# A change to a kernel

A Trainium2 kernel in raw Bass. Each change is traced through the code before it is run; then its result is given, and at the end why.

## The inputs

The reference program's inputs, by name, type and shape:

~~~text
L0_attn_a_x: float32 [16, 512, 128]
L0_attn_a_W_in: float32 [128, 512]
L0_attn_a_conv_w: float32 [4, 1, 256]
L0_attn_a_conv_b: float32 [256]
L0_attn_a_W_x: float32 [256, 96]
L0_attn_a_W_dt: float32 [64, 256]
L0_attn_a_b_dt: float32 [256]
L0_attn_a_A_log: float32 [256, 16]
L0_attn_a_D: float32 [256]
L0_attn_a_W_out: float32 [256, 128]
L0_attn_b_Wq: float32 [256, 128]
L0_attn_b_Wk: float32 [256, 128]
L0_attn_b_Wv: float32 [512, 128]
L0_attn_b_Wa: float32 [8, 128]
L0_attn_b_A_log: float32 [8]
L0_attn_b_dt_bias: float32 [8]
L0_attn_b_q_conv_w: float32 [256, 1, 4]
L0_attn_b_k_conv_w: float32 [256, 1, 4]
L0_attn_b_v_conv_w: float32 [512, 1, 4]
L0_attn_b_Wg: float32 [512, 128]
L0_attn_b_Wo: float32 [128, 512]
L0_attn_b_o_norm_w: float32 [64]
L0_ffn_gamma1: float32 [128]
L0_ffn_Wq: float32 [128, 128]
L0_ffn_bq: float32 [128]
L0_ffn_Wdown: float32 [128, 64]
L0_ffn_bdown: float32 [64]
L0_ffn_Wup: float32 [64, 256]
L0_ffn_bup: float32 [256]
L0_ffn_Wo: float32 [128, 128]
L0_ffn_bo: float32 [128]
L0_ffn_gamma2: float32 [128]
L0_ffn_Wg: float32 [128, 8]
L0_ffn_bg: float32 [8]
L0_ffn_We: float32 [8, 128, 128]
~~~

## The kernel

This version passes the check below. Parts that the changes do not touch are left out, as marked.

~~~python
import concourse.bass as bass
from concourse import mybir
from contextlib import ExitStack, contextmanager
F32 = mybir.dt.float32
BF16 = mybir.dt.bfloat16
ALU = mybir.AluOpType
ACT = mybir.ActivationFunctionType
AXX = mybir.AxisListType.X
P = 128
B = 16
T = 512
DM = 128
NT = T // P
LN_EPS = 1e-5
CH = 256
CT = CH // P
ST = 16
RK = 64
TAPS = 4
PAD = TAPS - 1
# ... lines 21 to 23 left out
EX = 8
RMS_EPS = 1e-6
RH = 8
RN = 32
RV = 64
HH = 2
J = RH // HH
# ... lines 31 to 38 left out
class Batch:
    def __init__(self, i, c):
        self.i, self.c, self.slot = i, c, c % 2
    def index(self):
        return self.i * 2 + self.c
    def count(self, per=1, k=None):
        return self.i * (2 * per) + self.c * per + (per if k is None else k)
    def slot_count(self, per):
        return self.i * per + (self.c // 2 + 1) * per
    def near(self, d):
        return Batch(self.i, self.c + d)
class Chain:
    def __init__(self, eng, sem, per=0):
        self.eng, self.sem, self.per, self.i, self.n = eng, sem, per, 0, 0
    def round(self, i):
        self.i, self.n = i, 0
    def __call__(self, ins):
        self.n += 1
        ins.then_inc(self.sem, 1)
        self.eng.wait_ge(self.sem, self.i.count(self.per, self.n) if isinstance(self.i, Batch) else self.i * self.per + self.n)
    def end(self):
        assert self.n == self.per, self.n
def alloc(nc, ctx, tag=""):
    def sb(name, shape, dt=F32):
        return ctx.enter_context(nc.sbuf_tensor(tag + name, shape, dt))
    def sem(name):
        return nc.alloc_semaphore(tag + name)
# ... lines 66 to 70 left out
def bc(ap, *shape):
    return ap.broadcast_to(list(shape))
# ... lines 73 to 76 left out
    for tb in range(NT):
        last = nc.vector.bn_stats(stats[:, tb, :], src[:, tb, :])
    link(last)
    nc.vector.memset(stats[:, NT, :], 0.0)
    for tb in range(NT):
        last = nc.vector.bn_aggr(mv[:, tb, :], stats[:, tb, :])
    link(last)
def power(pool, dst, src, exponent):
    return pool.tensor_tensor(dst, src, exponent, ALU.pow)
def normalise(nc, src, dst, mv, rstd):
    for tb in range(NT):
        last = nc.vector.tensor_scalar(dst[:, tb, :], src[:, tb, :], mv[:, tb, 0:1], rstd[:, tb:tb + 1],
                                       ALU.subtract, ALU.mult)
    return last
def rows(x, b):
    return x[b].rearrange("(n p) d -> p n d", p=P)
def state_space(nc, x_in, x_out, w):
    RA, RB, RS, RP, RC = 4, 3, 4, 4, 3
    NK = ST * CT
    with layer_scope(nc) as ctx:
        sb, sem = alloc(nc, ctx)
# ... lines 98 to 109 left out
        ident = sb("ss_ident", [P, P])
        pick = sb("ss_pick", [96, 2 * ST, P], BF16)
        xt = sb("ss_xt", [P, NT, DM])
        xn = sb("ss_xn", [P, NT, DM])
# ... lines 114 to 118 left out
        minus_half = sb("ss_minus_half", [P, NT])
        zT = sb("ss_zT", [P, PAD + T])
# ... lines 121 to 123 left out
        eg = sb("ss_eg", [P, CT, T])
# ... lines 125 to 138 left out
        ps = ctx.enter_context(nc.psum_tensor("ss_ps", [P, 8, 512], F32))
        weights_in, ident_ready, taps_ready = sem("ss_weights_in"), sem("ss_ident_ready"), sem("ss_taps_ready")
        a_exp, pool_step, dve_step = sem("ss_a_exp"), sem("ss_pool_step"), sem("ss_dve_step")
        x_loaded, z_ready, zT_ps, zT_ready = sem("ss_x_loaded"), sem("ss_z_ready"), sem("ss_zT_ps"), sem("ss_zT_ready")
        h_ps, gate_ps, u_ready, eh_ready = sem("ss_h_ps"), sem("ss_gate_ps"), sem("ss_u_ready"), sem("ss_eh_ready")
        eg_ready, h_ready, gate_ready = sem("ss_eg_ready"), sem("ss_h_ready"), sem("ss_gate_ready")
# ... lines 145 to 149 left out
        yT_ready, out_ps, xn_ready, stored = sem("ss_yT_ready"), sem("ss_out_ps"), sem("ss_xn_ready"), sem("ss_stored")
# ... lines 151 to 193 left out
        def _(act):
            act.wait_ge(weights_in, NW * 16)
            act.activation(a_neg[:, :, :], a_log[:, :, :], ACT.Exp).then_inc(a_exp, 1)
            with act.Fori(0, B) as i:
# ... lines 198 to 210 left out
                for n in range(ST):
                    for ct in range(CT):
# ... lines 213 to 215 left out
                        act.activation(dA[:, k % RA, :], dt[:, ct, :], ACT.Exp,
                                       scale=a_neg[:, ct, n:n + 1]).then_inc(dA_ready, 1)
# ... lines 218 to 361 left out
def pipelined(eng, body):
    first = Batch(0, 0)
    body(None, None, first)
    body(None, first, first.near(1))
    with eng.Fori(0, B // 2 - 1) as i:
        for c in (1, 2):
            n = Batch(i, c)
            body(n.near(-1), n, n.near(1))
    last = Batch(0, B - 1)
    body(last.near(-1), last, None)
    body(last, None, None)
def feed_forward(nc, tag, x_in, x_out, w):
# ... lines 374 to 376 left out
    with layer_scope(nc) as ctx:
        sb, sem = alloc(nc, ctx, tag)
        ident = sb("ident", [P, P])
        wq, wdown = sb("wq", [P, DM]), sb("wdown", [P, LAT])
        wup = sb("wup", [LAT, 2 * DM])
        wo, wg, we = sb("wo", [P, DM]), sb("wg", [P, EX]), sb("we", [P, EX, DM])
        g1, g2, bdown = sb("g1", [P, 1]), sb("g2", [P, 1]), sb("bdown", [LAT, 1])
        b_q, b_up, bo, bg = sb("b_q", [P, DM]), sb("b_up", [P, 2 * DM]), sb("bo", [P, DM]), sb("bg", [P, EX])
        minus_half = sb("minus_half", [P, NT])
        xt, xc, z, zb = sb("xt", [P, 2, NT, DM]), sb("xc", [P, 2, NT, DM]), sb("z", [P, NT, DM]), sb("zb", [P, 2, NT, DM])
# ... lines 387 to 397 left out
        mix, comb, xn = sb("mix", [P, 2, EX, DM]), sb("comb", [P, NT, DM]), sb("xn", [P, NT, DM])
        ps = ctx.enter_context(nc.psum_tensor(tag + "ps", [P, 8, 512], F32))
        weights_in, pool_step, consts_ready = sem("weights_in"), sem("pool_step"), sem("consts_ready")
# ... lines 401 to 405 left out
        qk_ready, s_ps, s_ready, p_ready, pv_ready = sem("qk_ready"), sem("s_ps"), sem("s_ready"), sem("p_ready"), sem("pv_ready")
        o_done, attn_ready, attnT_ps, attnT_ready = sem("o_done"), sem("attn_ready"), sem("attnT_ps"), sem("attnT_ready")
        wo_ps, ms2_ready, r2_ready, xr_ready = sem("wo_ps"), sem("ms2_ready"), sem("r2_ready"), sem("xr_ready")
        h2_ready, h2T_ps, h2T_ready, lg_ps, lg_ready, eg_ready = sem("h2_ready"), sem("h2T_ps"), sem("h2T_ready"), sem("lg_ps"), sem("lg_ready"), sem("eg_ready")
        gates_ready, ex_ps, mixed, summed, xn_ready, stored = sem("gates_ready"), sem("ex_ps"), sem("mixed"), sem("summed"), sem("xn_ready"), sem("stored")
# ... lines 411 to 448 left out
        def _(pool):
# ... lines 450 to 465 left out
            def body(post, mid, pre):
                if pre:
                    pool.wait_ge(var_ready, pre.count())
                    power(pool, rstd[:, :], var[:, :], minus_half[:, :]).then_inc(rstd_ready, 1)
                if post:
                    pool.wait_ge(ms2_ready, post.count())
                    power(pool, r2[:, :], ms2[:, :], minus_half[:, :]).then_inc(r2_ready, 1)
                if pre:
                    pool.wait_ge(ms_ready, pre.count())
                    power(pool, r1[:, :], ms[:, :], minus_half[:, :]).then_inc(r1_ready, 1)
                if mid:
                    values(mid, 0)
                if pre:
                    pool.wait_ge(z_ready, pre.count())
                    pool.wait_ge(r1_ready, pre.count())
                    pool.tensor_tensor(hn[:, :, :], z[:, :, :], bc(r1[:, :].unsqueeze(2), P, NT, DM),
                                       ALU.mult).then_inc(h_ready, 1)
                if mid:
                    values(mid, 1)
                if post:
                    pool.wait_ge(xc_ready, post.count())
                    pool.tensor_tensor(xr[:, :, :], x1[:, :, :], xc[:, post.slot, :, :], ALU.add).then_inc(xr_ready, 1)
                if pre:
                    pool.tensor_tensor(zb[:, pre.slot, :, :], z[:, :, :], bc(bo[:, :].unsqueeze(1), P, NT, DM),
                                       ALU.add).then_inc(zb_ready, 1)
                if mid:
                    values(mid, 2)
                    values(mid, 3)
            pipelined(pool, body)
        @block.scalar
        def _(act):
# ... lines 497 to 500 left out
            def body(post, mid, pre):
                if post:
                    act.wait_ge(attnT_ps, post.count())
                    act.activation(attnT[:, :], ps[:, TURN, :], ACT.Copy).then_inc(attnT_ready, 1)
                if mid:
                    exponentials(mid, 0)
                    exponentials(mid, 1)
                if post:
                    act.wait_ge(h2T_ps, post.count())
                    act.activation(h2T[:, :], ps[:, TURN, :], ACT.Copy, scale=g2[:, :]).then_inc(h2T_ready, 1)
                    act.wait_ge(lg_ready, post.count())
                    act.activation(lg[:, :, :], lg[:, :, :], ACT.Exp).then_inc(eg_ready, 1)
                if mid:
                    exponentials(mid, 2)
                if pre:
                    act.wait_ge(hT_ps, pre.count())
                    act.activation(hT[:, :], ps[:, KV0, :], ACT.Copy, scale=g1[:, :]).then_inc(hT_ready, 1)
                    if post:
                        act.wait_ge(xr_ready, post.count())
                    act.wait_ge(x_loaded[pre.slot], pre.slot_count(16))
                    act.activation(xc[:, pre.slot, :, :], xt[:, pre.slot, :, :], ACT.Copy).then_inc(xc_ready, 1)
                    act.wait_ge(qd_ps, pre.count())
                    act.activation(down[:, :], ps[0:LAT, KV0 + 1, :], ACT.Identity, bias=bdown[:, :]).then_inc(down_ready, 1)
                if mid:
                    exponentials(mid, 3)
                if post:
                    act.wait_ge(gates_ready, post.count())
                    for tb in range(NT):
                        if tb >= 2:
                            act.wait_ge(summed, post.count(NT, tb - 1))
                        for half in range(2):
                            act.wait_ge(ex_ps, post.count(2 * NT, 2 * tb + half + 1))
                            for e in range(half * HE, (half + 1) * HE):
                                last = act.activation(mix[:, tb % 2, e, :],
                                                      ps[:, EX0 + half, (e % HE) * DM:(e % HE + 1) * DM],
                                                      ACT.Copy, scale=lg[:, tb, e:e + 1])
                            last.then_inc(mixed, 1)
            pipelined(act, body)
        @block.vector
        def _(dve):
# ... lines 541 to 608 left out
            def scaled(n):
                dve.wait_ge(r2_ready, n.count())
                nc.vector.tensor_tensor(h2[:, :, :], x1[:, :, :], bc(r2[:, :].unsqueeze(2), P, NT, DM),
                                        ALU.mult).then_inc(h2_ready, 1)
# ... lines 613 to 619 left out
            def gates(n):
                dve.wait_ge(eg_ready, n.count())
                post_link(nc.vector.tensor_reduce(out=gsum[:, :], in_=lg[:, :, :], op=ALU.add, axis=AXX))
                post_link(nc.vector.reciprocal(gsum[:, :], gsum[:, :]))
                nc.vector.tensor_tensor(lg[:, :, :], lg[:, :, :], bc(gsum[:, :].unsqueeze(2), P, NT, EX),
                                        ALU.mult).then_inc(gates_ready, 1)
            def experts(n, tb):
                dve.wait_ge(mixed, n.count(2 * NT, 2 * tb + 2))
                nc.vector.tensor_reduce(out=comb[:, tb, :], in_=mix[:, tb % 2, :, :].rearrange("p e f -> p f e"),
                                        op=ALU.add, axis=AXX).then_inc(summed, 1)
                if tb == NT - 1:
                    dve.wait_ge(summed, n.count(NT))
                    dve.wait_ge(xr_ready, n.count())
                    dve.wait_ge(stored, n.count(16))
                    nc.vector.tensor_tensor(xn[:, :, :], xr[:, :, :], comb[:, :, :], ALU.add).then_inc(xn_ready, 1)
                    post_link.end()
            def body(post, mid, pre):
                if mid:
                    scores(mid, 0)
                    scores(mid, 1)
                if pre:
                    statistics(pre)
                if mid:
                    less_maximum(mid, 0)
                if post:
                    attended(post)
                if mid:
                    scores(mid, 2)
                if pre:
                    normalised(pre, mid)
                if mid:
                    less_maximum(mid, 1)
                if post:
                    scaled(post)
                if mid:
                    weighted(mid, 0)
                    scores(mid, 3)
                if post:
                    logits(post)
                if mid:
                    less_maximum(mid, 2)
                    weighted(mid, 1)
                if post:
                    gates(post)
                if mid:
                    less_maximum(mid, 3)
                if pre:
                    projected(pre)
                if post:
                    experts(post, 0)
                if mid:
                    weighted(mid, 2)
                if post:
                    experts(post, 1)
                    experts(post, 2)
                if mid:
                    weighted(mid, 3)
                if post:
                    experts(post, 3)
            pipelined(dve, body)
        @block.tensor
        def _(pe):
            pe.wait_ge(weights_in, NW * 16)
            pe.wait_ge(consts_ready, 1)
            def scores(n, tb):
                pe.wait_ge(qk_ready, n.count(NT, tb + 1))
                if tb >= 2:
                    pe.wait_ge(s_ready, n.count(NT, tb - 1))
# ... lines 688 to 695 left out
            def body(post, mid, pre):
# ... lines 697 to 703 left out
                if post:
# ... lines 705 to 708 left out
                    last.then_inc(wo_ps, 1)
# ... lines 710 to 722 left out
                if pre:
                    pe.wait_ge(h_ready, pre.count())
# ... lines 725 to 727 left out
                    pe.wait_ge(hT_ready, pre.count())
# ... lines 729 to 733 left out
                    pe.wait_ge(down_ready, pre.count())
# ... lines 735 to 747 left out
def normalised_columns(nc, x_in, zt_d):
    with layer_scope(nc) as ctx:
        sb, sem = alloc(nc, ctx)
        ident, minus_half = sb("nz_ident", [P, P]), sb("nz_minus_half", [P, NT])
        xt, z, zT = sb("nz_xt", [P, 2, NT, DM]), sb("nz_z", [P, NT, DM]), sb("nz_zT", [P, 2, PAD + T])
        stats, mv = sb("nz_stats", [P, NT + 1, 6]), sb("nz_mv", [P, NT, 2])
        var, rstd = sb("nz_var", [P, NT]), sb("nz_rstd", [P, NT])
        ps = ctx.enter_context(nc.psum_tensor("nz_ps", [P, 2, 512], F32))
        pool_step, consts_ready, dve_step = sem("nz_pool_step"), sem("nz_consts_ready"), sem("nz_dve_step")
        x_loaded = [sem("nz_x_loaded0"), sem("nz_x_loaded1")]
        stored = [sem("nz_stored0"), sem("nz_stored1")]
# ... lines 759 to 762 left out
        def _(sp):
            for a in range(2):
                sp.dma_start(xt[:, a, :, :], rows(x_in, a)).then_inc(x_loaded[a], 16)
            with sp.Fori(0, B // 2 - 1) as i:
                for a in range(2):
                    sp.wait_ge(z_ready, i * 2 + a + 1)
                    sp.dma_start(xt[:, a, :, :], rows(x_in, i * 2 + 2 + a)).then_inc(x_loaded[a], 16)
        @block.gpsimd
        def _(pool):
# ... lines 772 to 775 left out
            pool.memset(minus_half[:, :], -0.5).then_inc(consts_ready, 1)
            pool.wait_ge(consts_ready, 1)
            with pool.Fori(0, B) as i:
                pool.wait_ge(var_ready, i + 1)
                power(pool, rstd[:, :], var[:, :], minus_half[:, :]).then_inc(rstd_ready, 1)
        @block.vector
        def _(dve):
            link = Chain(dve, dve_step, 4)
            with dve.Fori(0, B // 2) as i:
                link.round(i)
                for a in range(2):
                    dve.wait_ge(x_loaded[a], i * 16 + 16)
                    norm_statistics(nc, link, xt[:, a, :, :], stats, mv)
                    nc.vector.tensor_scalar(var[:, :], mv[:, :, 1], LN_EPS, None, ALU.add).then_inc(var_ready, 1)
                    dve.wait_ge(rstd_ready, i * 2 + a + 1)
                    dve.wait_ge(zT_ps, i * 2 + a)
                    normalise(nc, xt[:, a, :, :], z, mv, rstd).then_inc(z_ready, 1)
# ... lines 793 to 804 left out
        def _(act):
            act.wait_ge(consts_ready, 1)
            with act.Fori(0, B // 2) as i:
                for a in range(2):
                    act.wait_ge(zT_ps, i * 2 + a + 1)
                    act.wait_ge(stored[a], i * 16)
                    act.activation(zT[:, a, PAD:PAD + T], ps[:, 0, :], ACT.Copy).then_inc(zT_ready, 1)
                    act.wait_ge(zT_ready, i * 2 + a + 1)
                    act.dma_start(zt_d[:, i * 2 + a, :], zT[:, a, :]).then_inc(stored[a], 16)
            for a in range(2):
                act.wait_ge(stored[a], B // 2 * 16)
def projections(nc, zt_d, k_d, q_d, d_d, v_d, w):
    NP = T // PCH
    KD, VD = RH * RN, RH * RV
    VT = P // B
    NV = PCH // VT
    with layer_scope(nc) as ctx:
        sb, sem = alloc(nc, ctx)
# ... lines 823 to 836 left out
        ps = ctx.enter_context(nc.psum_tensor("pr_ps", [P, 8, 512], F32))
        weights_in, pool_step, consts_ready, a_ready, taps_ready = sem("pr_weights_in"), sem("pr_pool_step"), sem("pr_consts_ready"), sem("pr_a_ready"), sem("pr_taps_ready")
        dve_step = sem("pr_dve_step")
# ... lines 840 to 842 left out
        v_ps, v_exp, v_ready, stored = sem("pr_v_ps"), sem("pr_v_exp"), sem("pr_v_ready"), sem("pr_stored")
# ... lines 844 to 847 left out
        def _(sp):
            for dst, src in ((wq[:, :], w["Wq"]), (wk[:, :], w["Wk"]), (wv[:, :], w["Wv"]), (wa[:, :], w["Wa"])):
                sp.dma_start(dst, src).then_inc(weights_in, 16)
            for dst, src, n in ((cq, w["q_conv_w"], KD), (ck, w["k_conv_w"], KD), (cv, w["v_conv_w"], VD)):
                sp.dma_start(dst[:, :, :], bc(src.unsqueeze(0), P, TAPS, n)).then_inc(weights_in, 16)
            for j in range(J):
                sp.dma_start(a_log[RN * j:RN * (j + 1), :], bc(w["A_log"][j:j + 1, :], RN, HH)).then_inc(weights_in, 16)
                sp.dma_start(dt_b[RN * j:RN * (j + 1), :], bc(w["dt_bias"][j:j + 1, :], RN, HH)).then_inc(weights_in, 16)
            with sp.Fori(0, NP) as i:
                sp.wait_ge(z_ready, i)
                sp.dma_start(zb[:, :, :], zt_d[:, :, bass.ds(i * PCH, PAD + PCH)]).then_inc(z_in, 16)
                sp.wait_ge(d_ready, i + 1)
                for c in range(2):
                    sp.dma_start(d_d[i * 2 + c], dec[:, c, :, :, :].rearrange("p h b t -> p (h b t)")).then_inc(stored, 16)
                sp.wait_ge(kq_ready, i * 4 + 4)
                for c in range(2):
                    for a, dst in enumerate((q_d, k_d)):
                        sp.dma_start(dst[i * 2 + c], kq[:, a, c, :, :, :].rearrange("p h b t -> p (h b t)")).then_inc(stored, 16)
                sp.wait_ge(v_ready, i * NV + NV)
                for m in range(NV):
                    for h in range(HH):
                        sp.dma_start(v_d[h, bass.ds(i * PCH + m * VT, VT)].rearrange("t (b j) v -> (t b) (j v)", j=J),
                                     vv[:, m, h * J * RV:(h + 1) * J * RV]).then_inc(stored, 16)
            sp.wait_ge(stored, NP * NST * 16)
            for dst in (k_d, q_d, d_d):
                sp.dma_start(dst[2 * NP:2 * NP + 2], dst[0:2]).then_inc(stored, 16)
            sp.dma_start(v_d[:, T:T + PCH], v_d[:, 0:PCH]).then_inc(stored, 16)
            sp.wait_ge(stored, (NP * NST + 4) * 16)
        @block.gpsimd
        def _(pool):
# ... lines 878 to 882 left out
            pool.affine_select(out=blocks, in_=blocks, compare_op=ALU.is_ge, fill=0.0, base=RN - 1,
                               pattern=[[RN, J], [0, RN]], channel_multiplier=-1).then_inc(consts_ready, 1)
        @block.scalar
        def _(act):
            act.wait_ge(weights_in, NW * 16)
            act.activation(a_exp[:, :], a_log[:, :], ACT.Exp).then_inc(a_ready, 1)
            act.wait_ge(a_ready, 1)
            with act.Fori(0, NP) as i:
                act.wait_ge(z_in, i * 16 + 16)
                act.wait_ge(v_ps, i * NV)
                act.activation(zc[:, :].rearrange("p (t b) -> p b t", b=B), zb[:, :, :], ACT.Copy).then_inc(z_ready, 1)
                act.wait_ge(kq_ps, i + 1)
                act.activation(ex[:, :, :], ps[:, 0:4, :], ACT.Exp, scale=-1.0).then_inc(kq_exp, 1)
                act.wait_ge(du_ready, i + 1)
                act.activation(de[:, :, :], de[:, :, :], ACT.Exp, scale=-1.0).then_inc(de_ready, 1)
                for m in range(NV):
                    act.wait_ge(v_ps, i * NV + m + 1)
                    act.activation(ve[:, m, :], ps[:, 6 + m % 2, :], ACT.Exp, scale=-1.0).then_inc(v_exp, 1)
                act.wait_ge(kq_silu, i + 1)
                act.activation(sq[:, :, :], act_kq[:, :, :], ACT.Square).then_inc(kq_sq, 1)
# ... lines 903 to 905 left out
                act.wait_ge(stored, i * NST * 16)
                for h in range(HH):
                    last = act.activation(dec[:, :, h, :, :].rearrange("p c b t -> p c t b"),
                                          du[:, h, :].rearrange("p (c t b) -> p c t b", b=B, c=2), ACT.Exp,
                                          scale=-1.0)
# ... lines 911 to 914 left out
        def _(dve):
            dve.wait_ge(weights_in, NW * 16)
            for c, m, n in ((cq, wq, KD), (ck, wk, KD), (cv, wv, VD)):
                nc.vector.tensor_tensor(c[:, :, :], c[:, :, :], bc(m[:, :].unsqueeze(1), P, TAPS, n), ALU.mult)
            nc.vector.tensor_copy(wa_rep[:, :, :, :], bc(wa[:, :].rearrange("p (h j) -> p h j", h=HH).unsqueeze(3), P, HH, J, RN)).then_inc(taps_ready, 1)
# ... lines 920 to 922 left out
            with dve.Fori(0, NP) as i:
# ... lines 924 to 928 left out
                nc.vector.scalar_tensor_tensor(out=de[:, :, :], in0=du[:, :, :], scalar=-1.0, in1=du[:, :, :],
                                               op0=ALU.mult, op1=ALU.max).then_inc(du_ready, 1)
# ... lines 931 to 933 left out
                nc.vector.tensor_tensor(act_kq[:, :, :], act_kq[:, :, :], ps[:, 0:4, :], ALU.mult).then_inc(kq_silu, 1)
                for m in range(NV):
# ... lines 936 to 938 left out
                    if m == 0:
                        dve.wait_ge(stored, i * NST * 16)
                    nc.vector.tensor_tensor(vv[:, m, :], ve[:, m, :], ps[:, 6 + m % 2, :], ALU.mult).then_inc(v_ready, 1)
# ... lines 942 to 951 left out
                for a in range(2):
                    for h in range(HH):
                        def by_chunk(t):
                            return t[:, a * HH + h, :].rearrange("p (c t b) -> p c t b", b=B, c=2)
                        nc.vector.tensor_tensor(kq[:, a, :, h, :, :].rearrange("p c b t -> p c t b"),
                                                by_chunk(act_kq), by_chunk(sq), ALU.mult).then_inc(kq_ready, 1)
# ... lines 958 to 960 left out
        def _(pe):
            pe.wait_ge(taps_ready, 1)
            pe.wait_ge(consts_ready, 1)
            pe.wait_ge(weights_in, NW * 16)
            with pe.Fori(0, NP) as i:
# ... lines 966 to 972 left out
                for h in range(HH):
                    last = nc.tensor.matmul(ps[:, 4 + h, :], wa_rep[:, h, :, :].rearrange("p j n -> p (j n)"),
                                            zc[:, PAD * B:(PAD + PCH) * B], start=True, stop=True)
# ... lines 976 to 987 left out
def recurrence(nc, k_d, q_d, d_d, v_d, sq_d):
    SR = 2 * TCH
    NB = SR // BLK
    LD = 16 * (3 + HH)
    with layer_scope(nc) as ctx:
        sb, sem = alloc(nc, ctx)
        kc, qc, dc = sb("rc_kc", [P, 2, G, TCH]), sb("rc_qc", [P, 2, G, TCH]), sb("rc_dc", [P, 2, G, TCH])
        vc = sb("rc_vc", [P, 2, TCH, RV])
        kb, qb = sb("rc_kb", [P, 2, BLK, P]), sb("rc_qb", [P, 2, BLK, P])
        kt = sb("rc_kt", [P, 2, GRP, NC, P])
        state = sb("rc_state", [P, 2, G * RV])
        faded, arg = sb("rc_faded", [P, G * RV]), sb("rc_arg", [P, G * RV])
        delta = sb("rc_delta", [P, 2, CW])
        ring = sb("rc_ring", [P, 2, BLK, CW])
        ident = sb("rc_ident", [P, P])
        neg_head, one_head = sb("rc_neg_head", [P, J]), sb("rc_one_head", [P, J])
        own4, neg_own = sb("rc_own4", [P, NC, CG]), sb("rc_neg_own", [P, CG])
        ps = ctx.enter_context(nc.psum_tensor("rc_ps", [P, 8, 512], F32))
# ... lines 1006 to 1018 left out
        def _(sp):
            def load(par, chunk, t0):
                for dst, src in ((kc, k_d), (qc, q_d), (dc, d_d)):
                    sp.dma_start(dst[:, par, :, :].rearrange("p g t -> p (g t)"), src[chunk]).then_inc(chunk_in[par], 16)
                for h in range(HH):
                    sp.dma_start(vc[h * B * J:(h + 1) * B * J, par, :, :],
# ... lines 1025 to 1027 left out
            with sp.Fori(0, T // SR) as i:
                for blk in range(NB):
                    sp.wait_ge(q_copied, i * SR + (blk + 1) * BLK)
                    for c in range(NC):
                        for g in range(CG):
                            p0 = 32 * c + J * g
                            sp.dma_start(sq_d[p0:p0 + J, bass.ds(i * SR + blk * BLK, BLK), :],
                                         ring[p0:p0 + J, blk % 2, :, g * RV:(g + 1) * RV]).then_inc(ring_out[blk % 2], 16)
# ... lines 1036 to 1043 left out
        def _(pool):
            link = Chain(pool, pool_step)
            link(pool.memset(ident[:, :], 0.0))
            diagonal(pool, link, ident[:, :], 0, [[-1, P]])
            for m, value in ((neg_head, -1.0), (one_head, 1.0)):
                link(pool.memset(m[:, :], value))
                link(pool.affine_select(out=m[:, :], in_=m[:, :], compare_op=ALU.is_ge, fill=0.0, base=0,
                                        pattern=[[-RN, J]], channel_multiplier=1))
                link(pool.affine_select(out=m[:, :], in_=m[:, :], compare_op=ALU.is_ge, fill=0.0, base=RN - 1,
                                        pattern=[[RN, J]], channel_multiplier=-1))
            link(pool.memset(own4[:, :, :], -1.0))
            link(pool.affine_select(out=own4[:, :, :], in_=own4[:, :, :], compare_op=ALU.is_ge, fill=0.0, base=0,
                                    pattern=[[-32, NC], [-J, CG]], channel_multiplier=1))
            link(pool.affine_select(out=own4[:, :, :], in_=own4[:, :, :], compare_op=ALU.is_ge, fill=0.0, base=J - 1,
                                    pattern=[[32, NC], [J, CG]], channel_multiplier=-1))
            pool.memset(kt[:, :, :, :, :], 0.0).then_inc(consts_ready, 1)
            with pool.Fori(0, T // SR) as i:
                for s in range(SR):
# ... lines 1062 to 1064 left out
                    for c in range(NC):
                        pool.wait_ge(state_ready, i * SR * NC + NC * s + c + 1)
                        pool.tensor_tensor(faded[:, cols(c)].rearrange("p (g v) -> p g v", v=RV),
                                           state[:, (s + 1) % 2, cols(c)].rearrange("p (g v) -> p g v", v=RV),
                                           bc(dc[:, par, c * CG:(c + 1) * CG, s % TCH].unsqueeze(2), P, CG, RV),
                                           ALU.mult).then_inc(faded_ready, 1)
        @block.vector
        def _(dve):
            dve.wait_ge(consts_ready, 1)
            nc.vector.tensor_reduce(out=neg_own[:, :], in_=own4[:, :, :].rearrange("p c g -> p g c"), op=ALU.add,
                                    axis=AXX).then_inc(own_ready, 1)
# ... lines 1076 to 1078 left out
            def build(dst, slot, src, half, par, head, done):
                nc.vector.tensor_tensor(
                    dst[:, slot, :, :].rearrange("p t (g j) -> p t g j", j=J),
                    bc(src[:, par, :, half * BLK:(half + 1) * BLK].rearrange("p g t -> p t g").unsqueeze(3), P, BLK, G, J),
                    bc(head[:, :].unsqueeze(1).unsqueeze(1), P, BLK, G, J), ALU.mult).then_inc(done, 1)
# ... lines 1084 to 1086 left out
            with dve.Fori(0, T // SR) as i:
                for s in range(SR):
                    dve.wait_ge(r_ps, i * SR + s + 1)
                    nc.vector.tensor_tensor(delta[:, s % 2, :].rearrange("p (g v) -> p g v", v=RV),
                                            ps[:, RB + s % 2, :].rearrange("p (g v) -> p g v", v=RV),
                                            bc(neg_own[:, :].unsqueeze(2), P, CG, RV), ALU.mult).then_inc(delta_ready, 1)
                    for c in range(NC):
                        dve.wait_ge(up_ps, i * SR * NC + NC * s + c + 1)
                        dve.wait_ge(faded_ready, i * SR * NC + NC * s + c + 1)
                        nc.vector.tensor_tensor(arg[:, cols(c)], faded[:, cols(c)], ps[:, c, :],
                                                ALU.add).then_inc(arg_ready, 1)
# ... lines 1098 to 1107 left out
        def _(act):
            def copy_turned(slot, c0, n):
                for c in range(c0, c0 + n):
                    act.activation(kt[32 * c:32 * c + 32, slot, :, c, :],
                                   ps[32 * c:32 * c + 32, TB, :].rearrange("p (t m) -> p t m", t=GRP),
                                   ACT.Copy).then_inc(kt_copied, 1)
            def copy_answer(i, s):
# ... lines 1115 to 1117 left out
                act.activation(ring[:, s // BLK % 2, s % BLK, :], ps[:, QB, :], ACT.Copy).then_inc(q_copied, 1)
# ... lines 1119 to 1121 left out
            with act.Fori(0, T // SR) as i:
# ... lines 1123 to 1138 left out
        def _(pe):
            def place_values(bank, par, t):
                for c in range(NC):
                    last = nc.tensor.matmul(ps[32 * c:32 * c + 32, bank, :].rearrange("p (g v) -> p g v", v=RV),
                                            ident[:, 32 * c:32 * c + 32], bc(vc[:, par, t, :].unsqueeze(1), P, CG, RV),
                                            start=True, stop=False, skip_group_check=True)
            def turn_keys(slot, first):
                for t in range(GRP):
                    last = nc.tensor.transpose(ps[:, TB, t * P:(t + 1) * P], kb[:, slot, first + t, :], ident[:, :])
# ... lines 1148 to 1161 left out
            with pe.Fori(0, T // SR) as i:
# ... lines 1163 to 1179 left out
                    for c in range(NC):
                        nc.tensor.matmul(ps[:, c, :], kt[:, grp % 2, s % GRP, c, :], delta[:, s % 2, :],
                                         start=True, stop=True).then_inc(up_ps, 1)
                    if s % GRP == 0:
                        n = grp + 1
                        if n % 2 == 0:
                            pe.wait_ge(k_built, i * NB + n // 2 + 1)
                        turn_keys(n // 2 % 2, (n % 2) * GRP)
                    if (s + 1) % TCH == 0:
                        par = (s + 1) // TCH % 2
                        pe.wait_ge(chunk_in[par], i * LD + (2 * LD if par == 0 else LD))
                    place_values(RB + (s + 1) % 2, (s + 1) // TCH % 2, (s + 1) % TCH)
                answer(i, SR - 1)
# ... lines 1193 to 1231 stand in the diff
            link(pool.memset(ident[:, :], 0.0))
# ... lines 1233 to 1308 stand in the diff
    def layer(prefix):
        return {name[len(prefix):]: ap for name, ap in ins.items() if name.startswith(prefix)}
    x1, x2, x3 = (scratch(f"x{n}", [B, T, DM]) for n in (1, 2, 3))
    zt_d = scratch("zt_d", [P, B, PAD + T])
    chunks = T // TCH + 2
    k_d, q_d, d_d = (scratch(n, [chunks, P, G * TCH]) for n in ("k_d", "q_d", "d_d"))
    v_d = scratch("v_d", [HH, T + 2 * TCH, B * J, RV])
    sq_d = scratch("sq_d", [P, T, RV])
    a, b, f = layer("L0_attn_a_"), layer("L0_attn_b_"), layer("L0_ffn_")
    state_space(nc, a["x"], x1, a)
    feed_forward(nc, "f1_", x1, x2, f)
    normalised_columns(nc, x2, zt_d)
    projections(nc, zt_d, k_d, q_d, d_d, v_d, b)
    recurrence(nc, k_d, q_d, d_d, v_d, sq_d)
    outputs(nc, x2, x3, zt_d, sq_d, b)
    feed_forward(nc, "f2_", x3, out, f)
def kernel(**inputs):
    import numpy as _np
    import concourse.bacc as _bacc
# ... lines 1328 to 1334 stand in the diff
    nc = _bacc.Bacc("TRN2", target_bir_lowering=False, num_devices=1)
    arrays, ins = {}, {}
    for name, value in inputs.items():
        a = _np.asarray(value)
        if name in column:
# ... lines 1340 to 1346 stand in the diff
        elif name in taps:
            a = a[:, 0, :].T
        elif name in by_half:
            a = a.reshape(2, 4).T
        a = _np.ascontiguousarray(a)
        arrays[f"in_{name}"] = a
        ins[name] = nc.dram_tensor(f"in_{name}", a.shape, _mybir.dt.from_np(a.dtype), kind="ExternalInput").ap()
    out = nc.dram_tensor("out_x", (16, 512, 128), _mybir.dt.float32, kind="ExternalOutput").ap()
    hybrid(nc, ins, out)
    r = _run(nc, [arrays], core_ids=[0])
    return r.results[0]["out_x"]
~~~

## The check

Each version is built for the chip and then run in the instruction-level simulator with its race detector on. The run must end, and the outputs must be finite and agree with the reference within bounds. A version can fail by a data race, a semaphore race, a deadlock, NaN or inf, wrong values, a read of memory that it has not written, or a refusal by the build. The simulator fills memory that was never written with NaN and refuses most reads of bytes that still belong to an earlier tile.

## Change 1, to the kernel above

~~~diff
--- before.py
+++ after.py
@@ -1193,39 +1193,49 @@
 def outputs(nc, x_in, x_out, zt_d, sq_d, w):
     VD = RH * RV
     NVT = VD // P
+    OT, WO = 4, 6
     with layer_scope(nc) as ctx:
         sb, sem = alloc(nc, ctx)
         ident, minus_half = sb("po_ident", [P, P]), sb("po_minus_half", [P, NT, RH])
-        wg, wo, onorm = sb("po_wg", [P, VD]), sb("po_wo", [P, NVT, DM]), sb("po_onorm", [P, RV])
-        xt, xn, zT = sb("po_xt", [P, NT, DM]), sb("po_xn", [P, NT, DM]), sb("po_zT", [P, T])
-        s = sb("po_s", [P, NT, VD])
-        e, eg, o, o2 = sb("po_e", [P, NT, VD]), sb("po_eg", [P, NT, VD]), sb("po_o", [P, NT, VD]), sb("po_o2", [P, NT, VD])
+        wg, wo, onorm = sb("po_wg", [P, VD]), sb("po_wo", [P, NVT, DM]), sb("po_onorm", [P, 1])
+        xt, xn, zT = sb("po_xt", [P, NT, DM]), sb("po_xn", [P, NT, DM]), sb("po_zT", [P, 2, T])
+        s, e, o2 = sb("po_s", [P, 2, NT, VD]), sb("po_e", [P, NT, VD]), sb("po_o2", [P, NT, VD])
+        o, eg, y = sb("po_o", [P, NT, VD]), sb("po_eg", [P, NT, VD]), sb("po_y", [P, 2, NT, VD])
         ssum, rms = sb("po_ssum", [P, NT, RH]), sb("po_rms", [P, NT, RH])
         oT = sb("po_oT", [P, 2, VD])
         ps = ctx.enter_context(nc.psum_tensor("po_ps", [P, 8, 512], F32))
         weights_in, pool_step, consts_ready, dve_step = sem("po_weights_in"), sem("po_pool_step"), sem("po_consts_ready"), sem("po_dve_step")
-        loaded, g_ps, eg_ready, es_ready = sem("po_loaded"), sem("po_g_ps"), sem("po_eg_ready"), sem("po_es_ready")
-        o_ready, sq_ready, ss_ready, rms_ready, y_ready = sem("po_o_ready"), sem("po_sq_ready"), sem("po_ss_ready"), sem("po_rms_ready"), sem("po_y_ready")
+        loaded = [sem("po_loaded0"), sem("po_loaded1")]
+        xt_loaded, wo_ready = sem("po_xt_loaded"), sem("po_wo_ready")
+        g_ps, eg_ready, s_ready, sq_ready = sem("po_g_ps"), sem("po_eg_ready"), sem("po_s_ready"), sem("po_sq_ready")
+        o_ready, o2_ready, oe_ready, ss_ready, rms_ready, y_ready = sem("po_o_ready"), sem("po_o2_ready"), sem("po_oe_ready"), sem("po_ss_ready"), sem("po_rms_ready"), sem("po_y_ready")
         oT_ps, oT_ready, wo_ps, xn_ready, stored = sem("po_oT_ps"), sem("po_oT_ready"), sem("po_wo_ps"), sem("po_xn_ready"), sem("po_stored")
         block = ctx.enter_context(nc.Block())
-        NL = 2 + NT * HH
+        NL = 1 + NT * HH
         sq_v = sq_d.rearrange("(h b j) t v -> b h t j v", h=HH, j=J)
         @block.sync
         def _(sp):
             for dst, src in ((wg[:, :], w["Wg"]), (wo[:, :, :], w["Wo"].rearrange("(c p) n -> p c n", p=P)),
-                             (onorm[:, :], bc(w["o_norm_w"], P, RV))):
+                             (onorm[0:RV, :], w["o_norm_w"]), (onorm[RV:P, :], w["o_norm_w"])):
                 sp.dma_start(dst, src).then_inc(weights_in, 16)
-            with sp.Fori(0, B) as i:
-                sp.wait_ge(xn_ready, i)
-                sp.dma_start(xt[:, :, :], rows(x_in, i)).then_inc(loaded, 16)
-                sp.dma_start(zT[:, :], zt_d[:, i, PAD:PAD + T]).then_inc(loaded, 16)
-                for tb in range(NT):
-                    for h in range(HH):
-                        sp.dma_start(s[:, tb, h * J * RV:(h + 1) * J * RV].rearrange("p (j v) -> p j v", j=J),
-                                     sq_v[i, h, tb * P:(tb + 1) * P]).then_inc(loaded, 16)
-                sp.wait_ge(xn_ready, i + 1)
-                sp.dma_start(rows(x_out, i), xn[:, :, :]).then_inc(stored, 16)
-            sp.wait_ge(stored, B * 16)
+            sp.sem_inc(stored, 16)
+            def body(post, mid, pre):
+                if pre:
+                    if post:
+                        sp.wait_ge(sq_ready, post.count())
+                        sp.wait_ge(g_ps, post.count())
+                    sp.dma_start(zT[:, pre.slot, :], zt_d[:, pre.index(), PAD:PAD + T]).then_inc(loaded[pre.slot], 16)
+                    for tb in range(NT):
+                        for h in range(HH):
+                            sp.dma_start(s[:, pre.slot, tb, h * J * RV:(h + 1) * J * RV].rearrange("p (j v) -> p j v", j=J),
+                                         sq_v[pre.index(), h, tb * P:(tb + 1) * P]).then_inc(loaded[pre.slot], 16)
+                if post:
+                    sp.wait_ge(xn_ready, post.count())
+                    sp.dma_start(rows(x_out, post.index()), xn[:, :, :]).then_inc(stored, 16)
+                if mid:
+                    sp.dma_start(xt[:, :, :], rows(x_in, mid.index())).then_inc(xt_loaded, 16)
+            pipelined(sp, body)
+            sp.wait_ge(stored, B * 16 + 16)
         @block.gpsimd
         def _(pool):
             link = Chain(pool, pool_step)
@@ -1233,76 +1243,89 @@
             diagonal(pool, link, ident[:, :], 0, [[-1, P]])
             pool.memset(minus_half[:, :, :], -0.5).then_inc(consts_ready, 1)
             pool.wait_ge(consts_ready, 1)
-            with pool.Fori(0, B) as i:
-                pool.wait_ge(ss_ready, i + 1)
-                power(pool, rms[:, :, :], ssum[:, :, :], minus_half[:, :, :]).then_inc(rms_ready, 1)
+            def body(post, mid, pre):
+                if mid:
+                    pool.wait_ge(ss_ready, mid.count())
+                    power(pool, rms[:, :, :], ssum[:, :, :], minus_half[:, :, :]).then_inc(rms_ready, 1)
+                    pool.wait_ge(rms_ready, mid.count())
+                    pool.wait_ge(oe_ready, mid.count())
+                    pool.tensor_tensor(y[:, mid.slot, :, :].rearrange("p n (h v) -> p (n h) v", v=RV),
+                                       o[:, :, :].rearrange("p n (h v) -> p (n h) v", v=RV),
+                                       bc(rms[:, :, :].rearrange("p n h -> p (n h)").unsqueeze(2), P, NT * RH, RV),
+                                       ALU.mult).then_inc(y_ready, 1)
+            pipelined(pool, body)
         @block.scalar
         def _(act):
-            with act.Fori(0, B) as i:
-                act.wait_ge(loaded, (i * NL + NL) * 16)
-                act.activation(e[:, :, :], s[:, :, :], ACT.Exp, scale=-1.0).then_inc(es_ready, 1)
-                act.wait_ge(g_ps, i + 1)
-                act.activation(eg[:, :, :], ps[:, 0:NT, :], ACT.Exp, scale=-1.0).then_inc(eg_ready, 1)
-                act.wait_ge(o_ready, i + 1)
-                act.activation(o2[:, :, :], o[:, :, :], ACT.Square).then_inc(sq_ready, 1)
-                for tb in range(NT):
-                    act.wait_ge(oT_ps, i * NT + tb + 1)
-                    act.activation(oT[:, tb % 2, :], ps[:, 4 + tb % 2, :], ACT.Copy).then_inc(oT_ready, 1)
+            def body(post, mid, pre):
+                if mid:
+                    act.wait_ge(loaded[mid.slot], mid.slot_count(NL * 16))
+                    act.activation(e[:, :, :], s[:, mid.slot, :, :], ACT.Sigmoid).then_inc(s_ready, 1)
+                    act.activation(s[:, mid.slot, :, :], s[:, mid.slot, :, :], ACT.Square).then_inc(sq_ready, 1)
+                    act.wait_ge(g_ps, mid.count())
+                    if post:
+                        act.wait_ge(oe_ready, post.count())
+                    act.activation(eg[:, :, :], ps[:, 0:NT, :], ACT.Sigmoid).then_inc(eg_ready, 1)
+                    act.wait_ge(o_ready, mid.count())
+                    act.activation(o2[:, :, :], o[:, :, :], ACT.Square).then_inc(o2_ready, 1)
+                if post:
+                    for tb in range(NT):
+                        act.wait_ge(oT_ps, post.count(NT, tb + 1))
+                        act.activation(oT[:, tb % 2, :], ps[:, OT + tb % 2, :], ACT.Copy).then_inc(oT_ready, 1)
+            pipelined(act, body)
         @block.vector
         def _(dve):
-            dve.wait_ge(weights_in, 3 * 16)
-            link = Chain(dve, dve_step, 8)
-            with dve.Fori(0, B) as i:
-                link.round(i)
-                dve.wait_ge(es_ready, i + 1)
-                link(nc.vector.tensor_scalar(e[:, :, :], e[:, :, :], 1.0, None, ALU.add))
-                link(nc.vector.reciprocal(e[:, :, :], e[:, :, :]))
-                link(nc.vector.tensor_tensor(o[:, :, :], s[:, :, :], s[:, :, :], ALU.mult))
-                nc.vector.tensor_tensor(o[:, :, :], o[:, :, :], e[:, :, :], ALU.mult).then_inc(o_ready, 1)
-                dve.wait_ge(eg_ready, i + 1)
-                link(nc.vector.tensor_scalar(eg[:, :, :], eg[:, :, :], 1.0, None, ALU.add))
-                link(nc.vector.reciprocal(eg[:, :, :], eg[:, :, :]))
-                link(nc.vector.tensor_tensor(eg[:, :, :].rearrange("p n (h v) -> p (n h) v", v=RV),
-                                             eg[:, :, :].rearrange("p n (h v) -> p (n h) v", v=RV),
-                                             bc(onorm[:, :].unsqueeze(1), P, NT * RH, RV), ALU.mult))
-                dve.wait_ge(sq_ready, i + 1)
-                link(nc.vector.tensor_reduce(out=ssum[:, :, :], in_=o2[:, :, :].rearrange("p n (h v) -> p n h v", v=RV),
-                                             op=ALU.add, axis=AXX))
-                nc.vector.tensor_scalar(ssum[:, :, :], ssum[:, :, :], 1.0 / RV, 1e-5, ALU.mult, ALU.add).then_inc(ss_ready, 1)
-                dve.wait_ge(o_ready, i + 1)
-                link(nc.vector.tensor_tensor(eg[:, :, :], eg[:, :, :], o[:, :, :], ALU.mult))
-                dve.wait_ge(rms_ready, i + 1)
-                nc.vector.tensor_tensor(o[:, :, :].rearrange("p n (h v) -> p (n h) v", v=RV),
-                                        eg[:, :, :].rearrange("p n (h v) -> p (n h) v", v=RV),
-                                        bc(rms[:, :, :].rearrange("p n h -> p (n h)").unsqueeze(2), P, NT * RH, RV),
-                                        ALU.mult).then_inc(y_ready, 1)
-                dve.wait_ge(wo_ps, i + 1)
-                dve.wait_ge(stored, i * 16)
-                nc.vector.tensor_tensor(xn[:, :, :], ps[:, 6, :].rearrange("p (n d) -> p n d", n=NT), xt[:, :, :],
-                                        ALU.add).then_inc(xn_ready, 1)
-                link.end()
+            dve.wait_ge(weights_in, 4 * 16)
+            nc.vector.tensor_tensor(wo[:, :, :], wo[:, :, :], bc(onorm[:, :].unsqueeze(2), P, NVT, DM),
+                                    ALU.mult).then_inc(wo_ready, 1)
+            link = Chain(dve, dve_step, 1)
+            def body(post, mid, pre):
+                if mid:
+                    link.round(mid)
+                    dve.wait_ge(sq_ready, mid.count())
+                    if post:
+                        dve.wait_ge(y_ready, post.count())
+                    nc.vector.tensor_tensor(o[:, :, :], s[:, mid.slot, :, :], e[:, :, :], ALU.mult).then_inc(o_ready, 1)
+                    dve.wait_ge(o2_ready, mid.count())
+                    link(nc.vector.tensor_reduce(out=ssum[:, :, :], in_=o2[:, :, :].rearrange("p n (h v) -> p n h v", v=RV),
+                                                 op=ALU.add, axis=AXX))
+                    nc.vector.tensor_scalar(ssum[:, :, :], ssum[:, :, :], 1.0 / RV, 1e-5, ALU.mult, ALU.add).then_inc(ss_ready, 1)
+                    dve.wait_ge(eg_ready, mid.count())
+                    nc.vector.tensor_tensor(o[:, :, :], o[:, :, :], eg[:, :, :], ALU.mult).then_inc(oe_ready, 1)
+                    link.end()
+                if post:
+                    dve.wait_ge(wo_ps, post.count())
+                    dve.wait_ge(xt_loaded, post.count(16))
+                    dve.wait_ge(stored, post.count(16))
+                    nc.vector.tensor_tensor(xn[:, :, :], ps[:, WO, :].rearrange("p (n d) -> p n d", n=NT), xt[:, :, :],
+                                            ALU.add).then_inc(xn_ready, 1)
+            pipelined(dve, body)
         @block.tensor
         def _(pe):
-            pe.wait_ge(weights_in, 3 * 16)
+            pe.wait_ge(wo_ready, 1)
             pe.wait_ge(consts_ready, 1)
-            with pe.Fori(0, B) as i:
-                pe.wait_ge(loaded, (i * NL + NL) * 16)
-                pe.wait_ge(eg_ready, i)
-                for tb in range(NT):
-                    last = nc.tensor.matmul(ps[:, tb, :], zT[:, tb * P:(tb + 1) * P], wg[:, :], start=True, stop=True)
-                last.then_inc(g_ps, 1)
-                pe.wait_ge(y_ready, i + 1)
-                for tb in range(NT):
-                    if tb >= 2:
-                        pe.wait_ge(oT_ready, i * NT + tb - 1)
-                    for c in range(NVT):
-                        last = nc.tensor.transpose(ps[:, 4 + tb % 2, c * P:(c + 1) * P], o[:, tb, c * P:(c + 1) * P], ident[:, :])
-                    last.then_inc(oT_ps, 1)
-                    pe.wait_ge(oT_ready, i * NT + tb + 1)
-                    for c in range(NVT):
-                        last = nc.tensor.matmul(ps[:, 6, tb * P:(tb + 1) * P], oT[:, tb % 2, c * P:(c + 1) * P],
-                                                wo[:, c, :], start=(c == 0), stop=(c == NVT - 1))
-                last.then_inc(wo_ps, 1)
+            def body(post, mid, pre):
+                if mid:
+                    pe.wait_ge(loaded[mid.slot], mid.slot_count(NL * 16))
+                    if post:
+                        pe.wait_ge(eg_ready, post.count())
+                    for tb in range(NT):
+                        last = nc.tensor.matmul(ps[:, tb, :], zT[:, mid.slot, tb * P:(tb + 1) * P], wg[:, :], start=True, stop=True)
+                    last.then_inc(g_ps, 1)
+                if post:
+                    pe.wait_ge(y_ready, post.count())
+                    for tb in range(NT):
+                        if tb >= 2:
+                            pe.wait_ge(oT_ready, post.count(NT, tb - 1))
+                        for c in range(NVT):
+                            last = nc.tensor.transpose(ps[:, OT + tb % 2, c * P:(c + 1) * P],
+                                                       y[:, post.slot, tb, c * P:(c + 1) * P], ident[:, :])
+                        last.then_inc(oT_ps, 1)
+                        pe.wait_ge(oT_ready, post.count(NT, tb + 1))
+                        for c in range(NVT):
+                            last = nc.tensor.matmul(ps[:, WO, tb * P:(tb + 1) * P], oT[:, tb % 2, c * P:(c + 1) * P],
+                                                    wo[:, c, :], start=(c == 0), stop=(c == NVT - 1))
+                    last.then_inc(wo_ps, 1)
+            pipelined(pe, body)
 def hybrid(nc, ins, out):
     def scratch(name, shape):
         return nc.dram_tensor(name, shape, F32).ap()
@@ -1328,7 +1351,7 @@
     from concourse import mybir as _mybir
     from concourse.bass_utils import run_bass_kernel_spmd as _run
     column = {"L0_attn_a_conv_b", "L0_attn_a_b_dt", "L0_attn_a_D", "L0_ffn_gamma1", "L0_ffn_gamma2"}
-    row = {"L0_ffn_bq", "L0_ffn_bup", "L0_ffn_bo", "L0_ffn_bg", "L0_attn_b_o_norm_w"}
+    row = {"L0_ffn_bq", "L0_ffn_bup", "L0_ffn_bo", "L0_ffn_bg"}
     turned = {"L0_attn_b_" + n for n in ("Wq", "Wk", "Wv", "Wa", "Wg", "Wo")}
     taps = {"L0_attn_b_" + n for n in ("q_conv_w", "k_conv_w", "v_conv_w")}
     by_half = {"L0_attn_b_A_log", "L0_attn_b_dt_bias"}
@@ -1340,7 +1363,7 @@
             a = a.reshape(-1, 128).T
         elif name in row:
             a = a.reshape(1, -1)
-        elif name == "L0_ffn_bdown":
+        elif name in ("L0_ffn_bdown", "L0_attn_b_o_norm_w"):
             a = a.reshape(-1, 1)
         elif name in turned:
             a = a.T
~~~

### Trace

1. The diff, hunk by hunk.
- Buffers: `onorm` shrinks to [P, 1]. `zT`, `s` and the new `y` get two slots. `e`, `o`, `eg`, `o2`, `xt` and `xn` stay single.
- Banks: g in 0 to 3, `OT` = 4 and 5, `WO` = 6.
- Semaphores: `loaded` becomes a pair, `NL` becomes 9, and `xt_loaded`, `wo_ready`, `s_ready`, `o2_ready` and `oe_ready` are new.
- Sync: loads `pre`, stores `post`, loads `xt` for `mid`. `stored` is primed with 16.
- Pool: takes over the multiplication by `rms`, into `y`.
- Scalar: Sigmoid and an in-place Square of `s`.
- Vector: folds `onorm` into `wo` and shortens the chain to 1.
- Tensor: matmuls of `mid`, then transposes and matmuls of `post`.
- Host: `o_norm_w` becomes a column.

2. Batch arithmetic. `pipelined` runs (–,–,0), (–,0,1), then for i = 0..6 (2i,2i+1,2i+2) and (2i+1,2i+2,2i+3), then (14,15,–) and (15,–,–). `count()` of batch k is k+1. `slot_count(144)` gives 144 for batches 0 and 1, 288 for 2 and 3, and 1152 for 14 and 15. Each slot gets 1 + 4·2 = 9 DMAs of 16, which is 144. The counts match.

3. Weights. Four DMAs match `4 * 16`. `o_norm_w` is (64, 1), placed in rows 0..63 and 64..127. Row p of chunk c of `wo` is feature 128c+p, whose v index is p % 64, so the folded scale is right. PE waits on `wo_ready`, which follows the wait for all of `weights_in`, so `wg` is covered as well.

4. Arithmetic. The old gate was s·s·1/(1+exp(-s)), and the new one is Square(s)·Sigmoid(s). The RMS is taken over o before the multiplication by eg, as before: `o2` comes from `o` and DVE waits for `o2_ready` before writing `o` again. The values agree.

5. Who frees a slot of `s`? Its readers are ACT (Sigmoid, Square) and then DVE: `tensor_tensor(o[:, :, :], s[:, mid.slot, :, :], e[:, :, :], ALU.mult).then_inc(o_ready, 1)`. SP reloads the slot after `sp.wait_ge(sq_ready, post.count())` and `sp.wait_ge(g_ps, post.count())`. `sq_ready` is the increment that lets the DVE read start, not one that marks its end. `g_ps` covers only the read of `zT`.
Run it at (0,1,2). SP waits for `sq_ready` >= 1 and `g_ps` >= 1, then issues the zT load and eight DMAs into s slot 0 for batch 2. DVE, at mid = 0, waits for `sq_ready` >= 1 and starts reading s slot 0, 2048 elements per partition. SP's earlier steps were (–,–,0), with no wait, and (–,0,1), with no wait because `post` is None. Its wait on `xn_ready` for batch 0 comes after these loads in its own program. No chain leads from the completion of `o_ready` to the DMA, so the write and the read are unordered.

6. Does the same hold in a middle trip? At (4,5,6), SP has already passed `xn_ready` for batch 3. DVE issued xn(3) in its body with mid = 4, after o(4). DVE is strict FIFO, and xn(3) also follows later waits in that body, such as the link after o(4) and `eg_ready`. The read of s slot 0 for batch 4 is therefore behind that wait. The hole of step 5 is at the prologue only, but nothing closes it there.

7. Single buffers. `e` for batch n is written after ACT passed `o_ready` of n-1, which closes it. `eg` is held by `oe_ready` of post. `o` is overwritten after `y_ready` of post. `ssum` for n comes after the same wait, and pool's power came before that y. `o2` for n needs `o_ready` of n, behind the linked reduction of n-1. `rms` is rewritten only after ss_ready(n), which follows y_ready(n-1).

8. `y` slots. y(n) waits for oe(n), which DVE issues after xn(n-2), itself behind `wo_ps` of n-2. The transposes of y(n-2) are finished by then.

9. `xt`, `xn` and `stored`. `xt` of mid is loaded after `xn_ready` of post. xn(k) waits for `stored` >= 16(k+1): the primed 16 plus k stores. The last wait, 272, is 16 + 16·16. Whether `sem_inc` is spelled as the builder wants is not visible in the printed lines. `xt_loaded` has only one load ahead at a time.

10. Banks 0 to 3: PE for mid waits for `eg_ready` of post. Banks 4 and 5 are guarded by `oT_ready`, at tb >= 2 and again after each turn, so both are free at the next batch.

11. Bank 6: can PE write WO for batch k while DVE reads it for k-1? Normally oT(k) on ACT comes after `o_ready` of k+1, and o(k+1) follows xn(k-1) on DVE, which orders the two. At the tail (15,–,–), ACT has no mid. PE needs y_ready(15), which rests on oe(15), and DVE issues that before xn(14). ACT goes from oT(14) straight to oT(15). Then PE's matmul into bank 6 has no wait on xn(14). The old code held `y_ready` behind DVE's earlier xn. This is a second unordered pair, and the Trainium skill's PSUM page says that two engines on one bank and quadrant collide without arbitration.

12. Deadlock check. SP's wait for sq_ready(n-1) needs only earlier work. xn(n-1) on DVE needs mid n, already loaded. PE's wait for y_ready(n-1) needs no later PE work. ACT's o_ready(n) needs y_ready(n-1), which depends only on earlier work. No cycle appears.

13. Operands: pool touches only SBUF in `y`, `o` and `rms`. DVE has one PSUM input in xn. Growth is 8 KiB for `s`, 16 KiB for `y` and 2 KiB for `zT`, which is small for this function.

14. Weighing. The reload of s slot 0 for batch 2 against DVE's read for batch 0 is unordered on every schedule and is met first. The bank 6 pair at the tail comes later. The race detector should report a data race.

Verdict before the run: it fails with a data race (chance of passing: 4 in 100).

### Result

The version failed with a data race.

~~~text
RaceCondition: Single-core race (core 0)
WRITE(po_s) without proper synchronization with prior op READ(po_s) which is DVE instruction #6146, but this WRITE is only synchronized with DVE instructions through #6145. The current op is SDMA packets on HWDGE queue of SP (qSPDynamicHW) engines 0,1,2,3,4,5,6,7,8,9,10,11,12,13,14,15 (#2603 on engine 0).
Prior Instruction I-8038 : DVE TensorTensor wait:S[po_sq_ready]>=1 out=[dt.float32@po_o_set:[[2048, 128], [1, 2048]]] in=[dt.float32@po_s_set:[[4096, 128], [1, 2048]], dt.float32@po_e_set:[[2048, 128], [1, 2048]]] op=AluOpType.mult  update:S[po_o_ready]++1
Current Instruction I-7773 :  SP DMACopy out=[dt.float32@po_s_set:[[4096, 128], [64, 4], [1, 64]], R64[SP_bcreg0_lo:SP_bcreg0_hi]] in=[dt.float32@sq_d_set:R[SP_tmp_7771][[64, 128], [32768, 4], [1, 64]], R64[SP_bcreg0_lo:SP_bcreg0_hi]] queue=qSPDynamicHW mode=Copy oob_is_err=True cce_op=AluOpType.bypass single_packet=False ant_dge_precooked=True  update:S[po_loaded0]+=16
~~~

## Trying a fix

Step 5 found this: I-8038, DVE #6146, reads `po_s` slot 0, while SP's reload I-7773 follows DVE only through #6145. `sq_ready` starts that read; `o_ready` ends it, so SP must wait there. Step 11's unguarded bank `WO` needs PE to wait on `xn_ready`.

~~~diff
--- before.py
+++ after.py
@@ -1223,5 +1223,5 @@
                 if pre:
                     if post:
-                        sp.wait_ge(sq_ready, post.count())
+                        sp.wait_ge(o_ready, post.count())
                         sp.wait_ge(g_ps, post.count())
                     sp.dma_start(zT[:, pre.slot, :], zt_d[:, pre.index(), PAD:PAD + T]).then_inc(loaded[pre.slot], 16)
@@ -1314,4 +1314,5 @@
                 if post:
                     pe.wait_ge(y_ready, post.count())
+                    pe.wait_ge(xn_ready, post.count(1, 0))
                     for tb in range(NT):
                         if tb >= 2:
~~~

`o_ready` follows both ACT accesses and the DVE read of the slot, and `g_ps` still guards `zT`. `post.count(1, 0)` equals the batch index, so PE waits for the previous `xn` and for nothing at batch 0. Both waits depend only on earlier loads, stores and PE work, so no cycle arises. The remaining risk is a further fault that the early stop hid; the other single buffers appear ordered. Chance of passing: 88 in 100.

The patched version passed the check.

The run confirms that the patched version passes; it was not run on a chip. The patch cures the reload. The `WO` hunk, which no run tested alone, also holds the transposes behind the previous `xn`, although only the matmuls write that bank; a wait before the first of these would do. The forecast's "only on earlier loads, stores and PE work" is false: `o_ready` and `xn_ready` also need ACT and DVE work, and no cycle arises.

## Why change 1 failed

The rule comes from the message: a DMA's write must be synchronized with the completion of a compute engine's earlier read of the same bytes. The passing kernel before the change had `sp.wait_ge(xn_ready, i)` ahead of every load of `s`, which follows all of DVE's reads.

A chip would likely be harmed too (not run). Engines synchronize only through semaphores, per the Trainium skill's architecture page, so a DMA issued with no wait that covers the end of DVE's read can overwrite `s` while DVE still reads it.

The trace in hindsight. The forecast before the first run was right, and step 5 decided it with batches 0 and 2. Step 6 correctly limits that hole to the first reload. Step 11's second fault, bank 6 at the tail, is real by the code, though no run showed it: in the failing version ACT's last oT(15) copies need no `xn_ready`, and PE waits only on `y_ready` and `oT_ready`. The patched version makes PE wait on `xn_ready`, so it lacks it. Step 9's doubt about how `sem_inc` is spelled is settled: the build went through.

To carry over. When a loader's release is moved from the end of a batch to an earlier semaphore, list every reader of the reloaded slot and check that the waits before the reload, taken together, cover the end of each read. Test the first reload separately, where later waits have not yet covered for it.
